# A change to a kernel

A Trainium2 kernel in raw Bass. Each change is traced through the code before it is run; then its result is given, and at the end why.

## The inputs

From the reference program:

~~~python
kernel_name = 'mk_gnn_preln_d1_gnn_r64_26ff06'
~~~

The reference program's inputs, by name, type and shape:

~~~text
x: float32 [100000, 64]
src: int32 [25000]
dst: int32 [25000]
edge_attr_4: float32 [25000, 4]
L0_gnn_deg_hist: float32 [11]
L0_gnn_weight: float32 [1, 64, 64]
L0_gnn_W_e: float32 [3, 64]
L0_gnn_b_e: float32 [64]
L0_gnn_W_pre: float32 [192, 64]
L0_gnn_b_pre: float32 [64]
L0_gnn_W_post: float32 [832, 64]
L0_gnn_b_post: float32 [64]
L0_gnn_W_ih: float32 [192, 64]
L0_gnn_W_hh: float32 [192, 64]
L0_gnn_b_ih: float32 [192]
L0_gnn_b_hh: float32 [192]
~~~

## The kernel

This version passes the check below. Parts that the changes do not touch are left out, as marked.

~~~python
import concourse.bass as bass
from concourse import mybir
from contextlib import ExitStack
NODES, C, EDGES = 100000, 64, 25000
P = 128
BLOCKS = 25
GROUPS = 32
ROWS = P * GROUPS
STRIDE = (NODES - ROWS) // (BLOCKS - 1)
CHUNKS = 4
GC = GROUPS // CHUNKS
TILES = 8
EB = P * TILES
HALF = EB // 2
TH = TILES // 2
ALL_TILES = BLOCKS * TILES
EDGES_PADDED = BLOCKS * EB
RC = EDGES_PADDED // P
OUT_OF_RANGE = 1 << 20
BIG = 1.5e38
EPS = 1e-5
# ... lines 22 to 28 stand in the diff
        self.j, self.off = j, off
    def times(self, per, plus=0):
        c = per * self.off + plus
        return c if self.j is None else self.j * (2 * per) + c
    def pair(self, per):
        c = per * (self.off // 2 + 1)
        return c if self.j is None else self.j * per + c
    def next(self, n=1):
        return At(self.j, self.off + n)
    @property
    def par(self):
        return self.off % 2
def wait(e, sem, value):
    if isinstance(value, int) and value <= 0:
        return
    e.wait_ge(sem, value)
def gnn_kernel(nc, x, gidx, key_l, next_l, key_r, prev_r, key_b, attr_r, ew_l, ident, w_t, w_pre, w_post,
               wih_t, whh_t, we_t, b_pre, b_post, bih_c, bhh_c, bih_r, bhh_r, deg_hist, out):
    f32, bf16, i32 = mybir.dt.float32, mybir.dt.bfloat16, mybir.dt.int32
    ALU, ACT, AX = mybir.AluOpType, mybir.ActivationFunctionType, mybir.AxisListType.X
    ctx = ExitStack()
    with ctx:
        def sb(name, shape, dt=f32):
            return ctx.enter_context(nc.sbuf_tensor(name, shape, dt))
        def pb(name, shape):
            return ctx.enter_context(nc.psum_tensor(name, shape, f32))
        def sem(name):
# ... lines 56 to 63 left out
        GIDX = sb("GIDX", [P, ALL_TILES * 2], i32)
        SIDX = sb("SIDX", [P, ALL_TILES], i32)
        COEFS = sb("COEFS", [P, ALL_TILES, 4])
# ... lines 67 to 78 left out
        X = [sb(f"X{i}", [P, GROUPS, C]) for i in range(2)]
        XN = [sb(f"XN{i}", [P, GROUPS, C]) for i in range(2)]
        SQ = sb("SQ", [P, GROUPS, C])
# ... lines 82 to 89 left out
        SUM = sb("SUM", [P, GROUPS + 2 * TILES])
        MEAN = sb("MEAN", [P, GROUPS + 2 * TILES])
        SSQ = sb("SSQ", [P, GROUPS + 2 * TILES])
        VAR = sb("VAR", [P, GROUPS + 2 * TILES])
        RSTD = sb("RSTD", [P, GROUPS + 2 * TILES])
        IX = [sb(f"IX{i}", [P, 2 * TILES], i32) for i in range(2)]
# ... lines 96 to 102 stand in the diff
        COEF = [sb(f"COEF{i}", [P, TILES, 4]) for i in range(2)]
        VTS = sb("VTS", [P, EB])
        H = sb("H", [P, HALF])
        CAP = sb("CAP", [P, HALF])
        S = sb("S", [P, EB])
        MX = [sb(f"MX{i}", [P, EB]) for i in range(2)]
        MS = sb("MS", [P, TILES, 2 * C])
        M2 = sb("M2", [P, TILES, C])
        MST = sb("MST", [P, EB])
        T1 = sb("T1", [P, TH, 2 * C])
        OS = sb("OS", [P, TH, C])
        HOT = sb("HOT", [P, EB])
        RZ = sb("RZ", [P, TILES, 2 * C])
        TG = sb("TG", [P, TH, C])
        UG = sb("UG", [P, TILES, C])
        NG = sb("NG", [P, TILES, C])
        DG = sb("DG", [P, TILES, C])
        RES = [sb(f"RES{i}", [P, TILES, C]) for i in range(2)]
        SIX = [sb(f"SIX{i}", [P, TILES], i32) for i in range(2)]
# ... lines 122 to 179 left out
        ILG = sb("ILG", [P, ALL_TILES])
        NOEDGE = sb("NOEDGE", [P, 8])
        M1D = sb("M1D", [C, 2, C])
        names = """setup_loaded ident_loaded zeroed flags_made iota_made logs_ready split_saved split_loaded
# ... lines 184 to 193 stand in the diff
        def rows(t, start):
            return t[bass.ds(start, ROWS), :].rearrange("(p g) c -> p g c", p=P)
        loads = [
            (KR[:, :], key_r), (PR[:, :], prev_r), (AR_IN[:, :, :], attr_r), (KL[:, :], key_l), (NL[:, :], next_l),
            (KB, key_b), (GIDX[:, :], gidx), (EW[:, :], ew_l), (DH[:, :], deg_hist.partition_broadcast(P)),
# ... lines 199 to 207 left out
        for k in range(3):
            base = C + 4 * C * k
            cols = slice(C * k, C * k + C)
            loads += [(OW1[0:C, cols], w_post[base:base + C, :]), (OW1[C:P, cols], w_post[base + 3 * C:base + 4 * C, :]),
                      (OW2[0:C, cols], w_post[base + 2 * C:base + 3 * C, :]), (OW2[C:P, cols], w_post[base + C:base + 2 * C, :]),
# ... lines 213 to 218 stand in the diff
            for to, of in loads:
                sp.dma_start(to, of).then_inc(q["setup_loaded"], 16)
            sp.dma_start(X[0][:, :, :], rows(x, 0)).then_inc(x_loaded[0], 16)
# ... lines 222 to 231 left out
            sp.wait_ge(q["late_made"], 1)
            sp.dma_start(late_cell, LATEI[:, :]).then_inc(q["late_saved"], 16)
            sp.wait_ge(q["late_saved"], 16)
            sp.dma_start(LATE[0:1, 0:BLOCKS], late_cell.rearrange("b a -> a b")).then_inc(q["late_loaded"], 16)
# ... lines 236 to 242 left out
            for j in range(PARTS):
                for i in range(PARTS):
                    at = (j * PARTS + i) * AR
                    sp.dma_start(WAUG[at:at + AR, 0:C], wau_rows[:, j, :]).then_inc(q["split_loaded"], 16)
# ... lines 247 to 253 left out
            def load_attributes(b):
                start = b.times(EB)
                start = start if isinstance(start, int) else sp.snap(start)
                wait(sp, q["qk_done"], b.next(-1).times(2))
# ... lines 258 to 263 left out
            def step(i, more=True):
                here = i.times(STRIDE)
                here = here if isinstance(here, int) else sp.snap(here)
                if i.j is not None or i.off > 0:
                    sp.wait_ge(stored[1 - i.par], i.next(-1).pair(16))
                    sp.sem_inc(q["blocks_final"], 1)
                if more:
                    then = i.next().times(STRIDE)
                    then = then if isinstance(then, int) else sp.snap(then)
                    sp.dma_start(X[1 - i.par][:, :, :], rows(x, then)).then_inc(x_loaded[1 - i.par], 16)
                    load_attributes(i.next())
                sp.wait_ge(q["out_done"], i.times(CHUNKS, CHUNKS))
                sp.dma_start(rows(out, here), X[i.par][:, :, :]).then_inc(stored[i.par], 16)
            step(At(None, 0))
            step(At(None, 1))
            with sp.Fori(0, (BLOCKS - 3) // 2) as j:
                step(At(j, 2))
                step(At(j, 3))
            step(At(None, BLOCKS - 1), more=False)
            sp.wait_ge(stored[0], At(None, BLOCKS - 1).pair(16))
            sp.sem_inc(q["blocks_final"], 1)
        @block.gpsimd
        def _(pool):
# ... lines 287 to 303 left out
                      allow_small_or_imprecise_dtypes=True).then_inc(q["iota_made"], 1)
            pool.wait_ge(q["setup_loaded"], SETUP_LOADS)
            pool.wait_ge(q["tables_ready"], 1)
# ... lines 307 to 340 stand in the diff
                    pool.indirect_dma_start(
                        out, bass.IndirectOffsetOnAxis(index[:, t:t + 1], 0), results[:, t, :], None,
                        bounds_check=bound, oob_is_err=False).then_inc(done, 16)
            def send(b):
                number = b.times(1)
                number = number if isinstance(number, int) else pool.snap(number)
                with pool.If(any_late > 0):
                    for t in range(TILES):
                        pool.dma_start(parked[bass.ds(number, 1), :, C * t:C * t + C].rearrange("a p c -> p (a c)"),
# ... lines 350 to 368 stand in the diff
                with pool.Fori(0, BLOCKS) as b:
                    at = pool.snap(b * TILES)
                    pool.tensor_copy(SIX[0][:, :], SIDX[:, bass.ds(at, TILES)]).then_inc(q["park_index"], 1)
# ... lines 372 to 383 stand in the diff
        def _(dve):
            done = [0]
            base = [At(None, 0), 0]
# ... lines 387 to 389 left out
            def settle():
                dve.wait_ge(q["chain"], base[0].times(PER_STEP, base[1] + done[0]))
            def link(ins):
                chained(ins)
                settle()
            tt, ts, stt, copy = dve.tensor_tensor, dve.tensor_scalar, dve.scalar_tensor_tensor, dve.tensor_copy
            dve.wait_ge(q["setup_loaded"], SETUP_LOADS)
            dve.wait_ge(q["iota_made"], 1)
            copy(W2[:, :], KR[:, :])
            link(copy(LOC[:, :], PR[:, :]))
            link(tt(W2[:, :], W2[:, :], LOC[:, :], ALU.is_equal))
            copy(KEEP[:, :], W2[:, :]).then_inc(q["flags_made"], 1)
            ew_r = AR_IN[:, 3, :]
            for k in range(3):
                tt(AE[:, k, :], AR_IN[:, k, :], ew_r, ALU.mult)
            copy(AE[:, 3, :], ew_r)
            link(dve.memset(AE[:, 4, :], 1.0))
            for i in range(PARTS):
                link(copy(APART[:, i, :, :], AE[:, :, :]))
                if i < PARTS - 1:
                    link(tt(AE[:, :, :], AE[:, :, :], APART[:, i, :, :], ALU.subtract))
            dve.sem_inc(q["flags_made"], 1)
# ... lines 412 to 414 left out
            copy(LAST[:, :], LOC[:, RC - 1:RC]).then_inc(q["prep_ready"], 1)
# ... lines 416 to 418 left out
            dve.sem_inc(q["prep_ready"], 1)
# ... lines 420 to 422 left out
            ts(CNT_R[:, :], W2[:, :], -1.0, 1.0, ALU.mult, ALU.add).then_inc(q["flags_made"], 1)
# ... lines 424 to 431 left out
            copy(LATEI[:, :], LATEC[:, 2:3]).then_inc(q["late_made"], 1)
            dve.wait_ge(q["late_loaded"], 16)
            dve.tensor_reduce(LATE[:, BLOCKS:BLOCKS + 1], LATE[:, 0:BLOCKS - 3], AX, ALU.max).then_inc(q["any_late"], 1)
# ... lines 435 to 459 left out
            dve.sem_inc(q["prep_ready"], 1)
# ... lines 461 to 464 left out
            dve.sem_inc(q["flags_made"], 1)
# ... lines 466 to 469 left out
            dve.sem_inc(q["flags_made"], 1)
            dve.wait_ge(q["prep"], 4)
            link(tt(BV[:, :], TOUT[0:C, 0:1], BPC[:, :], ALU.add))
            dve.sem_inc(q["prep_ready"], 1)
            for g in range(2):
                for h in range(2):
                    r = slice(C * h, C * h + C)
                    tt(DW[r, g, r], TIN[r, C * g:C * g + C], WHH2[r, C * g:C * g + C], ALU.add)
                copy(SW[C:P, C * g:C * g + C], WIH2[C:P, C * g:C * g + C])
                tt(SW[0:C, C * g:C * g + C], TIN[0:C, C * g:C * g + C], WHH2[0:C, C * g:C * g + C], ALU.add)
            for h in range(2):
                r = slice(C * h, C * h + C)
                copy(DW[r, 2, r], WHH2[r, 2 * C:3 * C])
                copy(DW[r, 3, r], TIN[r, 2 * C:3 * C])
            copy(SW[0:C, 2 * C:3 * C], WHH2[0:C, 2 * C:3 * C])
            copy(SW[0:C, 3 * C:4 * C], TIN[0:C, 2 * C:3 * C])
            link(copy(SW[C:P, 3 * C:4 * C], WIH2[C:P, 2 * C:3 * C]))
            dve.wait_ge(q["prep"], 5)
            tt(DB[:, 0:2], EP[:, 0:2], BIC[:, 0:2], ALU.add)
            copy(DB[:, 2:3], BHC[:, 2:3])
            link(tt(DB[:, 3:4], EP[:, 2:3], BIC[:, 2:3], ALU.add))
            dve.wait_ge(q["split_loaded"], 16 * 11)
            link(copy(WAUG[:, C:P], WAUG[:, 0:C]))
            link(ts(WAUG[:, C:P], WAUG[:, 0:C], -1.0, None, ALU.mult))
            dve.wait_ge(q["prep"], 6)
            copy(W0[:, 0:RC // 2], GATE[:, 0, 0:RC // 2])
            link(copy(W0[:, RC // 2:RC], GATE[:, 0, P:P + RC // 2]))
            dve.sem_inc(q["prep_ready"], 1)
            copy(COEFS[:, :, 3], EW[:, :])
            dve.reciprocal(COEFS[:, :, 0], W0[:, :])
            dve.wait_ge(q["logs_ready"], 2)
            dve.reciprocal(ILG[:, :], LG[:, :])
            link(ts(COEFS[:, :, 1], LG[:, :], IAVG[:, 0:1], None, ALU.mult))
# ... lines 503 to 547 stand in the diff
                link(stt(T[:, :], GATE[:, 2, :], DB[:, 2:3], SR[c % 2][:, :], ALU.add, ALU.mult))
                dve.wait_ge(q["gates_done"], i.times(4 * CHUNKS, 4 * c + 4))
                wait(dve, q["tanh_d"], i.times(CHUNKS, c - 1))
                tt(U[c % 2][:, :], T[:, :], GATE[:, 3, :], ALU.add).then_inc(q["t_u"], 1)
            def mix(i, c):
                dve.wait_ge(q["tanh_d"], i.times(CHUNKS, c + 1))
                link(tt(D[:, :], HT[c % 2][:, :], NN[c % 2][:, :], ALU.subtract))
                dve.wait_ge(q["sig_z"], i.times(CHUNKS, c + 1))
                link(tt(D[:, :], D[:, :], SZ[c % 2][:, :], ALU.mult))
                wait(dve, q["to_done"], i.times(CHUNKS, c - 1))
                tt(Y[c % 2][:, :], D[:, :], NN[c % 2][:, :], ALU.add).then_inc(q["y_ready"], 1)
            def add_x(i, c):
                dve.wait_ge(q["to_done"], i.times(CHUNKS, c + 1))
                xs = X[i.par][:, GC * c:GC * c + GC, :].rearrange("p g c -> p (g c)")
                tt(xs, xs, TOUT[:, :], ALU.add).then_inc(q["out_done"], 1)
            def scan(i, h):
                cols = slice(HALF * h, HALF * h + HALF)
                dve.wait_ge(q["qk_evac"], i.times(2, h + 1))
                wait(dve, q["st_done"], i.times(1))
                wait(dve, q["o_done"], i.next(-1).times(2))
                first = h == 0 and i.j is None and i.off == 0
# ... lines 569 to 571 left out
                dve.tensor_tensor_scan(S[:, cols], EP[:, HALF:EB], H[:, :], s0, ALU.mult, ALU.add)
                dve.tensor_tensor_scan(MX[i.par][:, cols], CAP[:, :], EP[:, 0:HALF], m0, ALU.min, ALU.max)\
                    .then_inc(q["scan_done"], 1)
            def moments(i):
                dve.wait_ge(q["st_done"], i.times(1, 1))
                wait(dve, q["t2_done"], i.times(1))
                tt(MS[:, :, :], EPT, spread(COEF[i.par][:, :, 0], P), ALU.mult).then_inc(q["ms_read"], 1)
                dve.wait_ge(q["ms_read"], i.times(1, 1))
                link(tt(M2[:, :, :], MS[:, :, 0:C], MS[:, :, 0:C], ALU.mult))
                link(tt(MS[:, :, C:P], MS[:, :, C:P], M2[:, :, :], ALU.subtract))
                ts(MS[:, :, C:P], MS[:, :, C:P], 0.0, EPS, ALU.max, ALU.add).then_inc(q["v_ready"], 1)
            def post(b, h):
                tiles = slice(TH * h, TH * h + TH)
                dve.wait_ge(q["o_done"], b.times(2, h + 1))
                t1 = T1[:, :, :].rearrange("p t (k c) -> p t k c", k=2)
                scalers = spread(COEF[b.par][:, tiles, 1:3], C)
                link(tt(t1, EPW[:, :, C:3 * C].rearrange("p t (k c) -> p t k c", k=2), scalers, ALU.mult))
                link(tt(OS[:, :, :], T1[:, :, 0:C], T1[:, :, C:P], ALU.add))
                tt(HO[b.par][:, tiles, C:P], OS[:, :, :], EPW[:, :, 0:C], ALU.add).then_inc(q["od_done"], 1)
            def edge_gate_n(b, h):
                tiles = slice(TH * h, TH * h + TH)
                dve.wait_ge(q["sig_g"], b.times(2, h + 1))
                link(tt(TG[:, :, :], EPW[:, :, 2 * C:3 * C], RZ[:, tiles, 0:C], ALU.mult))
# ... lines 595 to 616 stand in the diff
                gate_n(i, 2)
# ... lines 618 to 642 stand in the diff
            base[:] = [At(None, 1), at_one - PER_STEP]
            step(At(None, 1))
            assert done[0] == PER_STEP, done[0]
            with dve.Fori(0, (BLOCKS - 3) // 2) as j:
                for k in range(2):
                    base[0] = At(j, 2 + k)
                    step(At(j, 2 + k))
            base[0] = At(None, BLOCKS - 1)
            step(At(None, BLOCKS - 1), new=False)
            last = At(None, BLOCKS - 1)
# ... lines 653 to 658 left out
        def _(act):
            def act_on(out_, in_, func, **kw):
                return act.activation(out_, in_, func, **kw)
            act.wait_ge(q["setup_loaded"], SETUP_LOADS)
            act.wait_ge(q["zeroed"], 1)
            act_on(LDH[:, :], DH[:, :], ACT.Ln, bias=ONE[:, 0:1])
            act_on(NOEDGE[:, 3:4], ONE[:, :], ACT.Ln, bias=ONE[:, 0:1]).then_inc(q["logs_ready"], 1)
# ... lines 666 to 677 stand in the diff
                    act_on(MS[:, :, C:P], MS[:, :, C:P], ACT.Sqrt).then_inc(q["std_ready"], 1)
                if new:
                    b = i.next()
                    act.wait_ge(q["var_ready"], b.times(1, 1))
                    act_on(VAR[:, :], VAR[:, :], ACT.Sqrt).then_inc(q["sd_ready"], 1)
            def take_h(i, c):
                act.wait_ge(q["td_done"], i.times(CHUNKS, c + 1))
                wait(act, q["gates_done"], i.times(4 * CHUNKS, 4 * (c - 1)))
                wait(act, q["y_ready"], i.times(CHUNKS, c - 1))
                act_on(HT[c % 2][:, :], TIN[:, :], ACT.Relu).then_inc(q["td_copied"], 1)
            def gates_rz(i, c):
                act.wait_ge(q["gates_done"], i.times(4 * CHUNKS, 4 * c + 1))
                wait(act, q["t_u"], i.times(CHUNKS, c - 1))
                act_on(SR[c % 2][:, :], GATE[:, 0, :], ACT.Sigmoid, bias=DB[:, 0:1]).then_inc(q["sig_r"], 1)
                act.wait_ge(q["gates_done"], i.times(4 * CHUNKS, 4 * c + 2))
                wait(act, q["y_ready"], i.times(CHUNKS, c - 1))
                act_on(SZ[c % 2][:, :], GATE[:, 1, :], ACT.Sigmoid, bias=DB[:, 1:2]).then_inc(q["sig_z"], 1)
            def gate_n(i, c):
                act.wait_ge(q["t_u"], i.times(CHUNKS, c + 1))
                wait(act, q["y_ready"], i.times(CHUNKS, c - 1))
                act_on(NN[c % 2][:, :], U[c % 2][:, :], ACT.Tanh, bias=DB[:, 3:4]).then_inc(q["tanh_d"], 1)
            def messages(i, h):
                act.wait_ge(q["qk_done"], i.times(2, h + 1))
                wait(act, q["scan_done"], i.times(2, h))
                act_on(H[0:C, :], EP[0:C, 0:HALF], ACT.Copy)
                act_on(H[C:P, :], EP[C:P, 0:HALF], ACT.Square)
                act_on(CAP[:, :], EP[:, HALF:EB], ACT.Copy, scale=2 * BIG, bias=-BIG).then_inc(q["qk_evac"], 1)
# ... lines 705 to 711 stand in the diff
                act.wait_ge(q["gru_u"], b.times(2, h + 1))
                act_on(NG[:, tiles, :], UG[:, tiles, :], ACT.Tanh).then_inc(q["tanh_g"], 1)
            def take_v(i):
                act.wait_ge(q["vt_done"], i.times(1, 1))
                wait(act, q["qk_done"], i.times(2))
                act_on(VTS[:, :], EP[:, :], ACT.Copy).then_inc(q["vt_copied"], 1)
            def take_moments(b):
                act.wait_ge(q["t2_done"], b.times(1, 1))
                wait(act, q["o_done"], b.times(2))
                act_on(MST[:, :], EP[:, :], ACT.Copy).then_inc(q["t2_copied"], 1)
            def take_ho(b):
# ... lines 723 to 735 stand in the diff
                gates_rz(i, 1)
                take_h(i, 2)
                messages(i, 1)
# ... lines 739 to 760 stand in the diff
                step(At(j, 2))
# ... lines 762 to 768 stand in the diff
                edge_gate_n(last, h)
        @block.tensor
        def _(pe):
# ... lines 772 to 793 left out
            pe.wait_ge(q["cnt_loaded"], 16)
            half = RC // 2
            tr(GATE[:, 0, 0:half], CNT_T[:, 0, :], ID[0:half, 0:half])
# ... lines 797 to 803 stand in the diff
                    last = tr(TIN[:, P * k:P * k + P], XN[i.par][:, g:g + 2, :].rearrange("p g c -> p (g c)"), ID[:, :])
                last.then_inc(q["td_done"], 1)
            def gates(i, c):
                pe.wait_ge(q["td_copied"], i.times(CHUNKS, c + 1))
                for g, free in enumerate((q["sig_r"], q["sig_z"], q["t_u"], q["t_u"])):
                    wait(pe, free, i.times(CHUNKS, c))
                    mm(GATE[:, g, :], DW[:, g, :], HT[c % 2][:, :], start=True, stop=True).then_inc(q["gates_done"], 1)
            def rows_out(i, c):
                pe.wait_ge(q["y_ready"], i.times(CHUNKS, c + 1))
                wait(pe, q["out_done"], i.times(CHUNKS, c))
                for k in range(4):
                    last = tr(TOUT[:, P * k:P * k + P], Y[c % 2][:, P * k:P * k + P], ID[:, :])
                last.then_inc(q["to_done"], 1)
            def tiles_turned(of, done_):
# ... lines 818 to 834 stand in the diff
                    pe.wait_ge(q["scan_done"], i.times(2, 1))
                cols = slice(HALF * h, HALF * h + HALF)
                att = ATT[i.par][:, cols]
# ... lines 838 to 840 left out
            def post(b, h, scans):
                pe.wait_ge(q["t2_copied"], b.times(1, 1))
                if scans is not None:
                    pe.wait_ge(q["scan_done"], scans.times(2, h + 1))
                elif h:
                    pe.wait_ge(q["od_done"], b.times(2, 1))
                for t in range(TH):
# ... lines 848 to 850 left out
                last.then_inc(q["o_done"], 1)
            def turn_sums(i):
                wait(pe, q["od_done"], i.times(2))
                pe.wait_ge(q["scan_done"], i.times(2, 2))
                for t in range(TILES):
                    last = tr(EPT[:, t, :], S[:, P * t:P * t + P], ID[:, :])
                last.then_inc(q["st_done"], 1)
# ... lines 858 to 863 stand in the diff
                pe.wait_ge(q["t3_copied"], b.times(1, 1))
                if h:
                    pe.wait_ge(q["gru_u"], b.times(2, 1))
                for a in range(2):
                    mm(EP[:, HALF * a:HALF * a + HALF], ONESB[:, :], SBIAS[:, :, :].rearrange("p a c -> p (a c)"),
                       start=True, stop=False, skip_group_check=True)
                    for t in (2 * a, 2 * a + 1):
# ... lines 871 to 893 stand in the diff
                turn_sums(i)
# ... lines 895 to 915 stand in the diff
            edge_gates(last, 0)
            edge_gates(last, 1)
def kernel(x, src, dst, edge_attr_4, L0_gnn_deg_hist, L0_gnn_weight, L0_gnn_W_e, L0_gnn_b_e, L0_gnn_W_pre, L0_gnn_b_pre,
# ... lines 919 to 924 left out
    def padded(a, value):
        return np.concatenate([a, np.full((pad,) + a.shape[1:], value, a.dtype)])
# ... lines 927 to 929 left out
    ends = np.full(1, NODES, dst.dtype), np.full(1, -1, dst.dtype)
# ... lines 931 to 934 left out
    arrays = {
        "x": x, "gidx": gidx, "key_l": by_tile(key), "next_l": by_tile(np.concatenate([key[1:], ends[0]])),
        "key_r": key.reshape(P, RC), "prev_r": np.concatenate([ends[1], key[:-1]]).reshape(P, RC),
        "key_b": key.reshape(BLOCKS, EB), "attr_r": attr.T.reshape(4, P, RC).transpose(1, 0, 2),
# ... lines 939 to 954 left out
~~~

## The check

Each version is built for the chip and then run in the instruction-level simulator with its race detector on. The run must end, and the outputs must be finite and agree with the reference within bounds. A version can fail by a data race, a semaphore race, a deadlock, NaN or inf, wrong values, a read of memory that it has not written, or a refusal by the build. The simulator fills memory that was never written with NaN and refuses most reads of bytes that still belong to an earlier tile. The race detector takes semaphore waits and drains, with what follows from them, as order. Queue order serves between TensorE's matmuls and transposes, except in the row-tile case below; on another engine it does not order a compute instruction's write after an earlier compute instruction's read, whatever the distance. It also counts as data races, when nothing orders them, two engines on one PSUM bank and 32-partition quadrant, reads included; two matmuls from different row tiles of one tiling mode into one bank and quadrant; and two Pool instructions in which different Q7 cores both read or both write the same 16 partitions, the cores being counted from each operand's start partition. A wait on an engine's compute instruction covers its earlier compute instructions. Most reads of SBUF or PSUM bytes last written under another tensor's name are refused, padding included.

## Change 1, to the kernel above

~~~diff
--- before.py
+++ after.py
@@ -22,7 +22,7 @@
 PARTS = 3
 AR = 5
 KEEP_ROW = PARTS * PARTS * AR
-PER_STEP = 31
+PER_STEP = 28
 assert STRIDE * (BLOCKS - 1) + ROWS == NODES and EDGES <= EDGES_PADDED
 class At:
     def __init__(self, j, off):
@@ -96,7 +96,7 @@
         XG = [sb(f"XG{i}", [P, TILES, 2, C]) for i in range(2)]
         EC = sb("EC", [P, TILES, 2, C])
         ESQ = sb("ESQ", [P, TILES * 2, C])
-        HS = sb("HS", [P, TILES, C])
+        RW = sb("RW", [P, TILES, 2])
         V = sb("V", [P, TILES, 2 * C])
         HO = [sb(f"HO{i}", [P, TILES, 2 * C]) for i in range(2)]
         XD = [sb(f"XD{i}", [P, TILES, C]) for i in range(2)]
@@ -184,10 +184,10 @@
             prep prep_ready cnt_saved cnt_loaded chain chain_act tables_ready
             x_loaded0 x_loaded1 stored0 stored1 blocks_final att_loaded0 att_loaded1
             td_done td_copied gates_done sig_r sig_z t_u tanh_d y_ready to_done out_done
-            xc_ready ec_ready squares var_ready sd_ready norm_done xg_used
+            means_ready xc_ready ec_ready squares var_ready sd_ready xn_done norm_done h_kept xd_kept
             vt_done vt_copied qk_done qk_evac scan_done st_done ms_read v_ready std_ready
-            t2_done t2_copied o_done od_done t3_done t3_copied g_done sig_g gru_u tanh_g res_done
-            gathered0 gathered1 scattered0 scattered1 late_made late_saved late_loaded any_late park_loaded park_index park_done index_copied index_seen""".split()
+            t2_done t2_copied o_done od_done t3_done t3_copied g_done sig_g gru_u tanh_g mix_done res_done
+            gathered0 gathered1 scattered0 scattered1 late_made late_saved late_loaded any_late park_loaded park_index park_done gather_index scatter_index count_seen""".split()
         q = {n: sem(n) for n in names}
         x_loaded, stored, att_loaded, gathered, scattered = (
             [q[n + "0"], q[n + "1"]] for n in ("x_loaded", "stored", "att_loaded", "gathered", "scattered"))
@@ -213,6 +213,10 @@
                       (STDW[:, k, :], w_post[base + 3 * C:base + 4 * C, :])]
         SETUP_LOADS = 16 * len(loads)
         block = ctx.enter_context(nc.Block())
+        def spread(ap, n):
+            return ap.unsqueeze(len(ap.shape)).to_broadcast(list(ap.shape) + [n])
+        E0 = GROUPS
+        E1 = GROUPS + 2 * TILES
         @block.sync
         def _(sp):
             sp.dma_start(ID[:, :], ident).then_inc(q["ident_loaded"], 16)
@@ -307,34 +311,55 @@
             pool.wait_ge(q["any_late"], 1)
             bound = pool.to_reg(NODES - 1)
             any_late = pool.value_load(LATE[0:1, BLOCKS:BLOCKS + 1], min_val=0, max_val=1)
-            def gather(b):
-                at = b.times(2 * TILES)
-                at = at if isinstance(at, int) else pool.snap(at)
-                wait(pool, q["xg_used"], b.next(-1).times(1))
-                pool.tensor_copy(IX[b.par][:, :], GIDX[:, bass.ds(at, 2 * TILES)]).then_inc(q["index_copied"], 1)
-                wait(pool, q["index_copied"], copies(b, 0))
-                pool.sem_inc(q["index_seen"], 1)
-                for t in range(TILES):
+            def seen(sem, count):
+                wait(pool, sem, count)
+                pool.sem_inc(q["count_seen"], 1)
+            def gather(b, part):
+                if part == 0:
+                    at = b.times(2 * TILES)
+                    at = at if isinstance(at, int) else pool.snap(at)
+                    pool.tensor_copy(IX[b.par][:, :], GIDX[:, bass.ds(at, 2 * TILES)]).then_inc(q["gather_index"], 1)
+                    if b.j is not None or b.off > 1:
+                        keep_x(b.next(-2))
+                        seen(q["xd_kept"], b.times(1, -1))
+                    seen(q["gather_index"], b.times(1, 1))
+                for t in range(TH * part, TH * part + TH):
                     for w in range(2):
                         pool.indirect_dma_start(
                             XG[b.par][:, t, w, :], None, x,
                             bass.IndirectOffsetOnAxis(IX[b.par][:, 2 * t + w:2 * t + w + 1], 0),
                             bounds_check=bound, oob_is_err=False).then_inc(gathered[b.par], 16)
-            def copies(b, scatter):
-                if scatter:
-                    return b.times(2, 4)
-                if b.j is None and b.off < 3:
-                    return b.off + 1
-                return b.times(2, -2)
+            def keep_x(b):
+                pool.tensor_copy(XD[b.par][:, :, :], XG[b.par][:, :, 0, :]).then_inc(q["xd_kept"], 1)
+            def centre_edges(b):
+                seen(q["means_ready"], b.times(2, 1))
+                wait_h = b.times(1)
+                if not (isinstance(wait_h, int) and wait_h <= 0):
+                    seen(q["h_kept"], wait_h)
+                pool.tensor_tensor(EC[:, :, :, :].rearrange("p t w c -> p (t w) c"),
+                                   XG[b.par][:, :, :, :].rearrange("p t w c -> p (t w) c"),
+                                   spread(MEAN[:, E0:E1], C), ALU.subtract).then_inc(q["ec_ready"], 1)
+            def centre_rows(b):
+                seen(q["means_ready"], b.times(2, 2))
+                wait_td = b.next(-1).times(CHUNKS)
+                if not (isinstance(wait_td, int) and wait_td <= 0):
+                    seen(q["td_done"], wait_td)
+                pool.tensor_tensor(XN[b.par][:, :, :], X[b.par][:, :, :], spread(MEAN[:, 0:E0], C), ALU.subtract)\
+                    .then_inc(q["xc_ready"], 1)
+            def finish(b):
+                if b.j is not None or b.off > 1:
+                    seen(scattered[b.par], b.next(-2).pair(16 * TILES))
+                seen(q["xd_kept"], b.times(1, 1))
+                seen(q["mix_done"], b.times(1, 1))
+                pool.tensor_tensor(RES[b.par][:, :, :], DG[:, :, :], XD[b.par][:, :, :], ALU.add)\
+                    .then_inc(q["res_done"], 1)
             def scatter(b, last=False):
                 at = b.times(TILES)
                 at = at if isinstance(at, int) else pool.snap(at)
-                wait(pool, scattered[b.par], b.next(-2).pair(16 * TILES))
-                pool.wait_ge(q["res_done"], b.times(1, 1))
-                pool.wait_ge(q["blocks_final"], BLOCKS if last else b.times(1, 2))
-                pool.tensor_copy(SIX[b.par][:, :], SIDX[:, bass.ds(at, TILES)]).then_inc(q["index_copied"], 1)
-                wait(pool, q["index_copied"], b.times(2, 5) if not last else b.off + BLOCKS + 1)
-                pool.sem_inc(q["index_seen"], 1)
+                pool.tensor_copy(SIX[b.par][:, :], SIDX[:, bass.ds(at, TILES)]).then_inc(q["scatter_index"], 1)
+                seen(q["res_done"], b.times(1, 1))
+                seen(q["scatter_index"], b.times(1, 1))
+                seen(q["blocks_final"], BLOCKS if last else b.times(1, 2))
                 send(b)
             def rows_to_out(index, results, done):
                 for t in range(TILES):
@@ -350,19 +375,39 @@
                                        RES[b.par][:, t, :]).then_inc(scattered[b.par], 16)
                 with pool.Else():
                     rows_to_out(SIX[b.par], RES[b.par], scattered[b.par])
-            gather(At(None, 0))
-            gather(At(None, 1))
-            gather(At(None, 2))
-            for k in range(2):
-                gather(At(None, 3 + k))
-                scatter(At(None, k))
+            def step(i, rows=True, more=True, ends=True):
+                if ends:
+                    finish(i.next(-2))
+                    scatter(i.next(-2))
+                if more:
+                    gather(i.next(2), 0)
+                else:
+                    keep_x(i)
+                if rows:
+                    centre_edges(i.next())
+                    centre_rows(i.next())
+                if more:
+                    gather(i.next(2), 1)
+            for b in range(2):
+                for part in range(2):
+                    gather(At(None, b), part)
+                if b == 0:
+                    centre_edges(At(None, 0))
+                    centre_rows(At(None, 0))
+            step(At(None, 0), ends=False)
+            step(At(None, 1), ends=False)
             with pool.Fori(0, (BLOCKS - 5) // 2) as j:
-                for k in range(2):
-                    gather(At(j, 5 + k))
-                    scatter(At(j, 2 + k))
-            scatter(At(None, BLOCKS - 3), last=True)
-            scatter(At(None, BLOCKS - 2), last=True)
-            scatter(At(None, BLOCKS - 1), last=True)
+                step(At(j, 2))
+                step(At(j, 3))
+            step(At(None, BLOCKS - 3))
+            step(At(None, BLOCKS - 2), more=False)
+            finish(At(None, BLOCKS - 3))
+            finish(At(None, BLOCKS - 2))
+            for b in range(BLOCKS - 3, BLOCKS):
+                if b == BLOCKS - 1:
+                    keep_x(At(None, b))
+                    finish(At(None, b))
+                scatter(At(None, b), last=True)
             for par in range(2):
                 pool.wait_ge(scattered[par], 16 * TILES * ((BLOCKS + 1 - par) // 2))
             with pool.If(any_late > 0):
@@ -372,12 +417,12 @@
                     pool.dma_start(RES[0][:, :, :].rearrange("p t c -> p (t c)"),
                                    parked[bass.ds(b, 1), :, :].rearrange("a p c -> p (a c)")).then_inc(q["park_loaded"], 16)
                     pool.wait_ge(q["park_index"], b + 1)
-                    pool.sem_inc(q["index_seen"], 1)
+                    pool.sem_inc(q["count_seen"], 1)
                     pool.wait_ge(q["park_loaded"], b * 16 + 16)
-                    pool.sem_inc(q["index_seen"], 1)
+                    pool.sem_inc(q["count_seen"], 1)
                     rows_to_out(SIX[0], RES[0], q["park_done"])
                     pool.wait_ge(q["park_done"], b * (16 * TILES) + 16 * TILES)
-                    pool.sem_inc(q["index_seen"], 1)
+                    pool.sem_inc(q["count_seen"], 1)
             with pool.Else():
                 pool.nop()
         @block.vector
@@ -503,45 +548,39 @@
             link(ts(ILG[:, :], ILG[:, :], AVG[:, 0:1], None, ALU.mult))
             link(tt(COEFS[:, :, 2], ILG[:, :], COEFS[:, :, 1], ALU.mult))
             dve.sem_inc(q["tables_ready"], 1)
-            def spread(ap, n):
-                return ap.unsqueeze(len(ap.shape)).to_broadcast(list(ap.shape) + [n])
-            E0 = GROUPS
-            E1 = GROUPS + 2 * TILES
-            def centre(b):
-                dve.wait_ge(x_loaded[b.par], b.pair(16))
-                link(dve.tensor_reduce(SUM[:, 0:E0], X[b.par][:, :, :], AX, ALU.add))
-                link(ts(MEAN[:, 0:E0], SUM[:, 0:E0], 1.0 / C, None, ALU.mult))
-                wait(dve, q["td_done"], b.next(-1).times(CHUNKS))
-                tt(XN[b.par][:, :, :], X[b.par][:, :, :], spread(MEAN[:, 0:E0], C), ALU.subtract)\
-                    .then_inc(q["xc_ready"], 1)
+            def edge_means(b):
                 dve.wait_ge(gathered[b.par], b.pair(16 * 2 * TILES))
                 xg = XG[b.par][:, :, :, :].rearrange("p t w c -> p (t w) c")
                 link(dve.tensor_reduce(SUM[:, E0:E1], xg, AX, ALU.add))
-                link(ts(MEAN[:, E0:E1], SUM[:, E0:E1], 1.0 / C, None, ALU.mult))
-                tt(EC[:, :, :, :].rearrange("p t w c -> p (t w) c"), xg, spread(MEAN[:, E0:E1], C), ALU.subtract)\
-                    .then_inc(q["ec_ready"], 1)
+                ts(MEAN[:, E0:E1], SUM[:, E0:E1], 1.0 / C, None, ALU.mult).then_inc(q["means_ready"], 1)
+            def row_means(b):
+                dve.wait_ge(x_loaded[b.par], b.pair(16))
+                link(dve.tensor_reduce(SUM[:, 0:E0], X[b.par][:, :, :], AX, ALU.add))
+                ts(MEAN[:, 0:E0], SUM[:, 0:E0], 1.0 / C, None, ALU.mult).then_inc(q["means_ready"], 1)
             def variance(b):
                 dve.wait_ge(q["squares"], b.times(2, 1))
-                dve.tensor_reduce(SSQ[:, 0:E0], SQ[:, :, :], AX, ALU.add)
+                dve.tensor_reduce(SSQ[:, E0:E1], ESQ[:, :, :], AX, ALU.add)
                 dve.wait_ge(q["squares"], b.times(2, 2))
-                link(dve.tensor_reduce(SSQ[:, E0:E1], ESQ[:, :, :], AX, ALU.add))
-                wait(dve, q["norm_done"], b.times(1))
+                link(dve.tensor_reduce(SSQ[:, 0:E0], SQ[:, :, :], AX, ALU.add))
+                wait(dve, q["xn_done"], b.times(1))
                 ts(VAR[:, :], SSQ[:, :], 1.0 / C, EPS, ALU.mult, ALU.add).then_inc(q["var_ready"], 1)
             def normalise(b):
                 dve.wait_ge(q["sd_ready"], b.times(1, 1))
                 link(dve.reciprocal(RSTD[:, :], VAR[:, :]))
-                link(tt(XN[b.par][:, :, :], XN[b.par][:, :, :], spread(RSTD[:, 0:E0], C), ALU.mult))
+                tt(XN[b.par][:, :, :], XN[b.par][:, :, :], spread(RSTD[:, 0:E0], C), ALU.mult).then_inc(q["xn_done"], 1)
+            def weighted(b):
                 at = b.times(TILES)
                 at = at if isinstance(at, int) else dve.snap(at)
-                ts(COEF[b.par][:, :, :], COEFS[:, bass.ds(at, TILES), :], 1.0, None, ALU.mult)
+                link(ts(COEF[b.par][:, :, :], COEFS[:, bass.ds(at, TILES), :], 1.0, None, ALU.mult))
                 rs = RSTD[:, E0:E1].rearrange("p (t w) -> p t w", w=2)
-                stt(HO[b.par][:, :, 0:C], EC[:, :, 0, :], 0.0, spread(rs[:, :, 0], C), ALU.max, ALU.mult)
-                link(stt(HS[:, :, :], EC[:, :, 1, :], 0.0, spread(rs[:, :, 1], C), ALU.max, ALU.mult))
-                copy(XD[b.par][:, :, :], XG[b.par][:, :, 0, :]).then_inc(q["xg_used"], 1)
+                link(tt(RW[:, :, :], rs, spread(COEF[b.par][:, :, 3], 2), ALU.mult))
                 wait(dve, q["vt_done"], b.times(1))
-                ew = spread(COEF[b.par][:, :, 3], C)
-                tt(V[:, :, 0:C], HO[b.par][:, :, 0:C], ew, ALU.mult)
-                tt(V[:, :, C:P], HS[:, :, :], ew, ALU.mult).then_inc(q["norm_done"], 1)
+                stt(V[:, :, :].rearrange("p t (w c) -> p t w c", w=2), EC[:, :, :, :], 0.0, spread(RW[:, :, :], C),
+                    ALU.max, ALU.mult).then_inc(q["norm_done"], 1)
+            def keep_h(b):
+                stt(HO[b.par][:, :, 0:C], EC[:, :, 0, :], 0.0,
+                    spread(RSTD[:, E0:E1].rearrange("p (t w) -> p t w", w=2)[:, :, 0], C), ALU.max, ALU.mult)\
+                    .then_inc(q["h_kept"], 1)
             def gate_n(i, c):
                 dve.wait_ge(q["sig_r"], i.times(CHUNKS, c + 1))
                 dve.wait_ge(q["gates_done"], i.times(4 * CHUNKS, 4 * c + 3))
@@ -595,22 +634,25 @@
                 tt(UG[:, tiles, :], TG[:, :, :], EPW[:, :, 3 * C:4 * C], ALU.add).then_inc(q["gru_u"], 1)
             def edge_mix(b):
                 dve.wait_ge(q["tanh_g"], b.times(2, 2))
-                wait(dve, scattered[b.par], b.next(-2).pair(16 * TILES)) if b.j is not None or b.off > 1 else None
+                wait(dve, q["res_done"], b.times(1))
                 link(tt(DG[:, :, :], HO[b.par][:, :, 0:C], NG[:, :, :], ALU.subtract))
                 link(tt(DG[:, :, :], DG[:, :, :], RZ[:, :, C:P], ALU.mult))
-                link(tt(DG[:, :, :], DG[:, :, :], NG[:, :, :], ALU.add))
-                tt(RES[b.par][:, :, :], DG[:, :, :], XD[b.par][:, :, :], ALU.add).then_inc(q["res_done"], 1)
+                tt(DG[:, :, :], DG[:, :, :], NG[:, :, :], ALU.add).then_inc(q["mix_done"], 1)
             def step(i, new=True, old=True):
                 p = i.next(-1)
                 done[0] = 0
                 gate_n(i, 0)
                 scan(i, 0)
                 mix(i, 0)
+                if new:
+                    edge_means(i.next())
                 if old:
                     post(p, 0)
                 gate_n(i, 1)
                 add_x(i, 0)
                 scan(i, 1)
+                if new:
+                    row_means(i.next())
                 mix(i, 1)
                 if old:
                     post(p, 1)
@@ -618,25 +660,29 @@
                 add_x(i, 1)
                 moments(i)
                 mix(i, 2)
-                if new:
-                    centre(i.next())
                 gate_n(i, 3)
                 add_x(i, 2)
                 if old:
                     edge_gate_n(p, 0)
-                mix(i, 3)
+                if new:
+                    variance(i.next())
                 if old:
                     edge_gate_n(p, 1)
+                mix(i, 3)
                 if new:
-                    variance(i.next())
+                    normalise(i.next())
+                    weighted(i.next())
                 add_x(i, 3)
                 if old:
                     edge_mix(p)
                 if new:
-                    normalise(i.next())
-            centre(At(None, 0))
+                    keep_h(i.next())
+            edge_means(At(None, 0))
+            row_means(At(None, 0))
             variance(At(None, 0))
             normalise(At(None, 0))
+            weighted(At(None, 0))
+            keep_h(At(None, 0))
             base[1] = done[0]
             step(At(None, 0), old=False)
             at_one = base[1] + done[0]
@@ -666,12 +712,12 @@
             act.wait_ge(q["prep_ready"], 5)
             act_on(LG[:, :], W0[:, :], ACT.Ln, bias=ONE[:, 0:1]).then_inc(q["logs_ready"], 1)
             def squares(b):
-                act.wait_ge(q["xc_ready"], b.times(1, 1))
+                act.wait_ge(q["ec_ready"], b.times(1, 1))
                 wait(act, q["var_ready"], b.times(1))
-                act_on(SQ[:, :, :], XN[b.par][:, :, :], ACT.Square).then_inc(q["squares"], 1)
-                act.wait_ge(q["ec_ready"], b.times(1, 1))
                 act_on(ESQ[:, :, :], EC[:, :, :, :].rearrange("p t w c -> p (t w) c"), ACT.Square)\
                     .then_inc(q["squares"], 1)
+                act.wait_ge(q["xc_ready"], b.times(1, 1))
+                act_on(SQ[:, :, :], XN[b.par][:, :, :], ACT.Square).then_inc(q["squares"], 1)
             def roots(i, new=True, cur=True):
                 if cur:
                     act.wait_ge(q["v_ready"], i.times(1, 1))
@@ -705,7 +751,7 @@
             def edge_gates_rz(b, h):
                 tiles = slice(TH * h, TH * h + TH)
                 act.wait_ge(q["g_done"], b.times(2, h + 1))
-                wait(act, q["res_done"], b.times(1))
+                wait(act, q["mix_done"], b.times(1))
                 act_on(RZ[:, tiles, :], EPW[:, :, 0:2 * C], ACT.Sigmoid).then_inc(q["sig_g"], 1)
             def edge_gate_n(b, h):
                 tiles = slice(TH * h, TH * h + TH)
@@ -723,13 +769,12 @@
                 act.wait_ge(q["t3_done"], b.times(1, 1))
                 wait(act, q["g_done"], b.times(2))
                 act_on(HOT[:, :], EP[:, :], ACT.Copy).then_inc(q["t3_copied"], 1)
+            def start(i):
+                take_h(i, 0)
+                take_v(i)
+                gates_rz(i, 0)
             def step(i, new=True, old=True):
                 p = i.next(-1)
-                take_h(i, 0)
-                take_v(i)
-                if old:
-                    take_moments(p)
-                gates_rz(i, 0)
                 take_h(i, 1)
                 messages(i, 0)
                 gate_n(i, 0)
@@ -739,22 +784,25 @@
                 gate_n(i, 1)
                 gates_rz(i, 2)
                 take_h(i, 3)
-                if old:
-                    take_ho(p)
                 gate_n(i, 2)
                 if new:
                     squares(i.next())
                 gates_rz(i, 3)
                 if old:
-                    edge_gates_rz(p, 0)
+                    take_ho(p)
                 gate_n(i, 3)
                 if old:
+                    edge_gates_rz(p, 0)
                     edge_gate_n(p, 0)
                     edge_gates_rz(p, 1)
                     edge_gate_n(p, 1)
                 roots(i, new)
+                take_moments(i)
+                if new:
+                    start(i.next())
             squares(At(None, 0))
             roots(At(None, -1), cur=False)
+            start(At(None, 0))
             step(At(None, 0), old=False)
             step(At(None, 1))
             with act.Fori(0, (BLOCKS - 3) // 2) as j:
@@ -762,7 +810,6 @@
                 step(At(j, 3))
             last = At(None, BLOCKS - 1)
             step(last, new=False)
-            take_moments(last)
             take_ho(last)
             for h in range(2):
                 edge_gates_rz(last, h)
@@ -797,7 +844,7 @@
             tr(GATE[:, 0, P:P + half], CNT_T[:, 1, :], ID[0:half, 0:half]).then_inc(q["prep"], 1)
             pe.wait_ge(q["tables_ready"], 1)
             def rows_in(i, c):
-                pe.wait_ge(q["norm_done"], i.times(1, 1))
+                pe.wait_ge(q["xn_done"], i.times(1, 1))
                 wait(pe, q["td_copied"], i.times(CHUNKS, c))
                 for k in range(4):
                     g = GC * c + 2 * k
@@ -818,17 +865,17 @@
                 for t in range(TILES):
                     last = tr(EPT[:, t, :], of[:, t, :], ID[:, :])
                 last.then_inc(done_, 1)
+            def turn_moments(i):
+                wait(pe, q["gru_u"], i.times(2))
+                pe.wait_ge(q["std_ready"], i.times(1, 1))
+                tiles_turned(MS, q["t2_done"])
             def turn_v(i):
-                wait(pe, q["gru_u"], i.next(-1).times(2))
+                pe.wait_ge(q["norm_done"], i.times(1, 1))
+                wait(pe, q["t2_copied"], i.times(1))
                 tiles_turned(V, q["vt_done"])
-            def turn_moments(b):
-                pe.wait_ge(q["vt_copied"], b.times(1, 2) if b.j is not None or b.off < BLOCKS - 1 else BLOCKS)
-                pe.wait_ge(q["std_ready"], b.times(1, 1))
-                tiles_turned(MS, q["t2_done"])
             def messages(i, h):
                 if h == 0:
                     pe.wait_ge(q["vt_copied"], i.times(1, 1))
-                    wait(pe, q["t2_copied"], i.times(1))
                     pe.wait_ge(att_loaded[i.par], i.pair(16 * (PARTS + 1)))
                 else:
                     wait(pe, q["od_done"], i.next(-1).times(2, 1))
@@ -858,6 +905,7 @@
             def turn_ho(b, sums):
                 if sums is not None:
                     pe.wait_ge(q["ms_read"], sums.times(1, 1))
+                pe.wait_ge(q["h_kept"], b.times(1, 1))
                 pe.wait_ge(q["od_done"], b.times(2, 2))
                 tiles_turned(HO[b.par], q["t3_done"])
             def edge_gates(b, h):
@@ -871,23 +919,22 @@
                         cols = slice(HALF * h + P * t, HALF * h + P * t + P)
                         last = mm(EPW[:, t, :], HOT[:, cols], SW[:, :], start=False, stop=t % 2 == 1, skip_group_check=True)
                 last.then_inc(q["g_done"], 1)
-            def step(i, old=True):
-                p = i.next(-1)
+            def start(i):
                 rows_in(i, 0)
                 turn_v(i)
-                if old:
-                    turn_moments(p)
+                gates(i, 0)
+            def step(i, new=True, old=True):
+                p = i.next(-1)
                 rows_in(i, 1)
-                gates(i, 0)
                 messages(i, 0)
+                gates(i, 1)
                 rows_in(i, 2)
-                gates(i, 1)
                 if old:
                     post(p, 0, i)
                 rows_out(i, 0)
                 messages(i, 1)
+                gates(i, 2)
                 rows_in(i, 3)
-                gates(i, 2)
                 if old:
                     post(p, 1, i)
                 rows_out(i, 1)
@@ -895,21 +942,22 @@
                 gates(i, 3)
                 if old:
                     turn_ho(p, i)
+                    edge_gates(p, 0)
                 rows_out(i, 2)
                 if old:
-                    edge_gates(p, 0)
                     edge_gates(p, 1)
                 rows_out(i, 3)
+                turn_moments(i)
+                if new:
+                    start(i.next())
+            start(At(None, 0))
             step(At(None, 0), old=False)
             step(At(None, 1))
             with pe.Fori(0, (BLOCKS - 3) // 2) as j:
                 step(At(j, 2))
                 step(At(j, 3))
             last = At(None, BLOCKS - 1)
-            step(last)
-            pe.wait_ge(q["ms_read"], BLOCKS)
-            pe.wait_ge(q["gru_u"], 2 * (BLOCKS - 1))
-            turn_moments(last)
+            step(last, new=False)
             post(last, 0, None)
             post(last, 1, None)
             turn_ho(last, None)
~~~

### Trace

1. Hunks in order.
- `PER_STEP` goes 31 to 28; `HS` gives way to `RW` [128,8,2]; semaphores are renamed or added (`means_ready`, `xn_done`, `h_kept`, `xd_kept`, `mix_done`, `gather_index`, `scatter_index`, `count_seen`); `spread`, `E0`, `E1` move up.
- Pool: `gather` splits in two parts; new `keep_x` (`XD`), `centre_edges` (`EC`), `centre_rows` (`XN`), `finish` (`RES`); new loop and tail.
- DVE: `centre` becomes two means; `normalise` splits into `normalise`, `weighted` (`COEF`, `RW`, `V`), `keep_h` (`HO`); `edge_mix` ends in `DG`; step reordered.
- ACT: squares swapped, `start` added, `take_moments` moves to the step's end.
- PE: new waits in `rows_in`, `turn_v`, `turn_moments`, `turn_ho`; reordered use of PSUM `EP`, `TIN`, `GATE`.

2. Link count. Old step: `gate_n` 4, `mix` 8, `moments` 2, `post` 4, `edge_gate_n` 2, `edge_mix` 3, `centre` 4, `variance` 1, `normalise` 3, total 31. New step: 4+8+2+4+2, `edge_mix` 2, two means 2, `variance` 1, `normalise` 1, `weighted` 2, total 28. It equals `PER_STEP`. The DVE tail (653 to 658) is left out.

3. Pool counts. Steps 0 and 1 gather blocks 2 and 3. The loop has 10 trips, steps 2 to 21. Step 22 gathers 24; step 23 runs `keep_x(23)` and centres 24. `keep_x(b-2)` is increment b-1, matching `b.times(1, -1)`: 1 for b=2, 23 for b=24. `finish(23)` needs 24 and `finish(24)` needs 25; both copies are issued earlier. In `finish(At(j,0))` and `finish(At(j,1))`, `b.next(-2).pair(128)` is 128j: block 10 (j=5) waits 640, the five even scatters 0 to 8. `finish(24)` waits 128·12, issued by `scatter(22)` before it. Each next scatter or gather of a parity is issued after the wait on the earlier total, so no other increments can meet these waits.

4. Is `IX[b.par]` overwritten while gather b-2 reads it, now that the `xg_used` wait is gone? `centre_edges(b-2)`, issued earlier (prologue for b=2), waited `means_ready` 2(b-2)+1, which follows `dve.wait_ge(gathered[b.par], ...)`. Closed. The gather into `XG` follows `seen(q["xd_kept"], ...)`, which covers `keep_x` and the earlier Pool read in `centre_edges`; the DVE reduce is covered by `means_ready`.

5. `XD`, `RES`, `SIX`, `DG`. `keep_x(i)` writes the `XD` that `finish(i-2)` read; `scatter(i-2)` sits between with `seen(q["res_done"], ...)`. In the tail `scatter(22)` waits 23 before `keep_x(24)`. `SIX` and `RES` writes follow the `scattered` wait in `finish`. `edge_mix(b)` waits `res_done` b before rewriting `DG`; `finish` waits `mix_done` b+1 before reading. `RZ` is rewritten after `mix_done` b. `NG` is rewritten after a later `gru_u`, which covers the last `tt` of `edge_mix`.

6. `EC`, `XN`, `MEAN`, `X`. `centre_edges(b)` waits `h_kept` b, the increment of `keep_h(b-1)`, covering `weighted(b-1)` and, through `variance`, the ACT square. `centre_rows(b)` waits `td_done` 4(b-1), all transposes of block b-2. `MEAN` is rewritten after `variance(b-1)`, which waited both squares and so both Pool reads. `add_x` writes `X` after that same chain. The unlinked `ts` reading `SUM` is covered by the next `link` before the next reduce. All new Pool operands are SBUF and start at partition 0, which agrees with the Trainium skill, GPSIMD Engine Reference: no PSUM access, each core on its own 16 partitions.

7. DVE neighbours. `RSTD` is linked before its three readers; its rewrite comes many links after `keep_h`. `COEF` and `RW` are each linked before use; `RW` is written by `weighted(0)` before its first read. `V` waits `vt_done` b. `keep_h(i+1)` writes the `HO` parity of i-1: `edge_mix` read it in a linked `tt`, and `turn_ho(i-1)` precedes it through `t3_copied`, `g_done`, `sig_g`. `turn_ho` now waits `h_kept` b+1. Values: relu(`EC`)·rstd·weight is the old product regrouped.

8. PSUM `EP`, in PE order, each write against the previous reader. `turn_v(i)`: `t2_copied` i, the increment of `take_moments(i-1)`. `messages(i,0)`: `vt_copied` i+1. `post(p,0)`: `scan_done` 2i+1. `messages(i,1)`: `od_done` 2p+1 and `scan_done` 2i+1. `post(p,1)`: `scan_done` 2i+2. `turn_sums`: `od_done` 2i. `turn_ho`: `ms_read` i+1. `edge_gates`: `t3_copied`, then `gru_u` 2p+1. `turn_moments(i)`: `gru_u` 2i, and `std_ready` i+1, which for i=0 covers the read in `moments`. Tail: `post(24,0)` waits `t2_copied` 25, now given inside the last ACT step. `MST` waits `o_done` 2b and `MS` waits `t2_done` i. In `start(i+1)`, `rows_in` waits `td_copied` 4i+4, `gates` waits `sig_r`, `sig_z`, `t_u` at 4i+4, and `take_h` waits `y_ready` 4i+3. No two engines meet on a bank.

9. Can step i deadlock? Pool `finish(i-2)` needs `mix_done` i-1 and `scatter(i-2)` needs `blocks_final` i, the store of block i-1; both come from DVE step i-1, which needs only Pool step i-1's `finish` and centring. `edge_means(i+1)` needs gather i+1, finished in Pool step i-1; `row_means(i+1)` needs SP step i, after that store. Within the step: PE `gates1` needs `take_h1` and DVE `gate_n0`; `post0` needs `scan0`; `messages1` needs DVE `post0`; `gates2` needs `gate_n1`; `moments` needs `turn_sums`. ACT `squares` needs the two means, both early in DVE's step. `add_x(i,2)` now needs `rows_out2`, behind `edge_gates(p,0)`, behind `take_ho`, behind `gates_rz(i,3)`; these need only DVE work up to `mix2`, issued before. `normalise` needs `roots`, behind ACT `edge_gate_n(p,1)`, whose DVE partner precedes `normalise`. `add_x(i,3)` needs `rows_out3`, needing `mix3`. No cycle appears. In the tail, `finish(22)` and `finish(23)` precede the wait for `blocks_final` 25, so `edge_mix(23)` and `edge_mix(24)` get `res_done` 23 and 24.

10. Operand legality. The `stt` in `weighted` takes [128,8,2,64] operands, three free dimensions, where the other printed `stt` calls have at most two. `V` and `EC` are contiguous, and the spread `RW` has steps 2, 1, 0, so each folds to at most [16,64]. The Trainium skill does not say how many dimensions this instruction accepts, and the printed lines do not show whether the builder folds them; this stays open. The Pool loop also holds more counted waits in registers, with no limit printed. SBUF use falls by about 2 KiB per partition.

11. Weighing. No race, count error or cycle follows from the printed lines. The riskiest new access is the gather into `XG[b.par]` against Pool's own reads, closed by `seen(q["xd_kept"], b.times(1, -1))`. The open risk is a build refusal of the four-dimensional `stt`, which would be met first but is not shown. The forecast is a pass, with moderate confidence.

Verdict before the run: it passes the check (chance of passing: 60 in 100).

### Result

The version passed the check.

## Why change 1 passed

A near version failed with a data race:

~~~text
RaceCondition: Single-core race (core 0)
WRITE(XD0) without proper synchronization with prior op READ(XD0) which is Pool instruction #739, but this WRITE is only synchronized with Pool instructions through #738.
Prior Instruction I-745 :  PL TensorTensor out=[dt.float32@RES0_set:[[512, 128], [1, 512]]] in=[dt.float32@DG_set:[[512, 128], [1, 512]], dt.float32@XD0_set:[[512, 128], [1, 512]]] op=AluOpType.add  update:S[res_done]++1
Current Instruction I-746 :  PL TensorCopy out=[dt.float32@XD0_set:[[512, 128], [1, 512]]] in=[dt.float32@XG0_set:[[1024, 128], [128, 8], [1, 64]]]  update:S[xd_kept]++1
~~~

From that version to this one:

~~~diff
--- before.py
+++ after.py
@@ -403,8 +403,8 @@
             step(At(None, BLOCKS - 2), more=False)
             finish(At(None, BLOCKS - 3))
-            keep_x(At(None, BLOCKS - 1))
             finish(At(None, BLOCKS - 2))
             for b in range(BLOCKS - 3, BLOCKS):
                 if b == BLOCKS - 1:
+                    keep_x(At(None, b))
                     finish(At(None, b))
                 scatter(At(None, b), last=True)
~~~

The weakest place is the reuse of `XD[b.par]` on Pool: `finish(b)` reads it and `keep_x(b+2)` overwrites it. The deciding rule comes from the check's statement: outside TensorE, queue order does not order a compute instruction's write after an earlier compute instruction's read, so a wait or an explicit drain must lie between them.

The near version issued `keep_x(At(None, BLOCKS - 1))` directly after `finish(At(None, BLOCKS - 3))`. Blocks 22 and 24 are both even, so both use `XD0`. The message shows I-745, a TensorTensor reading `XD0` that increments `res_done`, and I-746, a TensorCopy writing `XD0` that increments `xd_kept`. It names no blocks, but the two instructions are consecutive, and `finish(22)` followed by `keep_x(24)` is the only place in that version where a `keep_x` directly follows a `finish`.

The passing version moves `keep_x(24)` behind `scatter(22)` and `scatter(23)`. Their line `seen(q["res_done"], b.times(1, 1))` waits for 23 and then 24, and increment 23 is that of `finish(22)`. In the loop the same line protects the buffer, since `step(i)` runs `finish(i-2)`, `scatter(i-2)` and only then `keep_x(i)`.

The Trainium skill, GPSIMD Engine Reference, warns of a read of partitions that a different core wrote. Here both operands start at partition 0, so harm on a chip from the near version is not shown (not run).

The trace in hindsight. Step 5 decided it: "In the tail `scatter(22)` waits 23 before `keep_x(24)`" is the order that the near version lacked. Step 11 named the gather into `XG` as the riskiest access, whereas the near run failed on `XD0`. The result settles the doubts of step 10: the build accepts the `stt` in `weighted` and the Pool loop's counted waits. Step 8 rested on left-out lines for the PSUM layout and for `EPT` and `EPW` being views of `EP`. Step 9 rested on the left-out DVE tail for `edge_mix(24)`.

To carry over. When a read and a later overwrite of a two-slot buffer are moved onto the Pool queue, find the wait or explicit drain that lies between them and covers the read. Check the hand-written tail separately from the loop, because the tail can drop the call that carried that wait.
